# A change to a kernel

A Trainium2 kernel in raw Bass. Each change is traced through the code before it is run; then its result is given, and at the end why.

## The inputs

From the reference program:

~~~python
kernel_name = 'mk_gnn_resnorm_d2_gnn_r64_c28e3c'
~~~

The reference program's inputs, by name, type and shape:

~~~text
x: float32 [50000, 256]
src: int32 [12500]
dst: int32 [12500]
edge_attr_256: float32 [12500, 256]
L0_gnn_ln_w: float32 [256]
L0_gnn_ln_b: float32 [256]
L0_gnn_W1: float32 [256, 512]
L0_gnn_att_src1: float32 [8, 64]
L0_gnn_att_dst1: float32 [8, 64]
L0_gnn_b1: float32 [512]
L0_gnn_W2: float32 [512, 256]
L0_gnn_att_src2: float32 [1, 256]
L0_gnn_att_dst2: float32 [1, 256]
L0_gnn_b2: float32 [256]
L1_gnn_W1: float32 [256, 256]
L1_gnn_b1: float32 [256]
L1_gnn_W2: float32 [256, 256]
L1_gnn_b2: float32 [256]
L1_gnn_gamma: float32 [256]
L1_gnn_beta: float32 [256]
~~~

## The kernel

This version passes the check below. Parts that the changes do not touch are left out, as marked.

~~~python
from contextlib import ExitStack
import numpy as np
import concourse.bass as bass
from concourse import mybir
ALU = mybir.AluOpType
ACT = mybir.ActivationFunctionType
F32 = mybir.dt.float32
F32R = mybir.dt.float32r
BF16 = mybir.dt.bfloat16
I32 = mybir.dt.int32
AX_X = mybir.AxisListType.X
P = 128
# ... lines 13 to 19 left out
    def index(self, more=0):
        k = self.c + more
        if self.i is None:
            return k
        return self.i * self.per + k if k else self.i * self.per
    def slot(self, ring):
        return self.c % ring
# ... lines 27 to 32 left out
    def follows(self, k):
        return self.i is not None or self.c >= k
# ... lines 35 to 37 left out
    def at(self, item):
        return self[item.slot(len(self))]
    def count(self, item, inc=1):
        n = item.uses(len(self))
        return n if inc == 1 else n * inc
def apart(engine, k):
    engine.sem_inc(k.waits_passed[0], 1)
def done(instruction, sems, item, inc=1):
# ... lines 46 to 55 left out
def each_item(engine, items, per, *stages):
    def step(i, c):
        for lag, stage in enumerate(stages):
            if i is not None or 0 <= c - lag < items:
                stage(Item(i, c - lag, per))
    run(engine, items + len(stages) - 1, per, 2 * per, (items - 1) // per * per, step)
def each_item_lagged(engine, items, per, *stages):
    behind = max(lag for lag, _ in stages)
    def step(i, c):
        for lag, stage in stages:
            if i is not None or 0 <= c - lag < items:
                stage(Item(i, c - lag, per))
    run(engine, items + behind, per, (behind + 2 * per - 1) // per * per, (items - 1) // per * per, step)
class Shared:
    pass
def build(nc, x, src, dst, edge_attr, ln_w, ln_b, g_w1, att_src1, att_dst1, g_b1, g_w2, att_src2,
          att_dst2, g_b2, m_w1, m_b1, m_w2, m_b2, gamma, beta, out):
    N, D = x.shape
    (E,) = src.shape
    H, C = att_src1.shape
    HC = H * C
    KC = D // P
    MC = HC // P
    T = (E + P - 1) // P
    LAST = E - (T - 1) * P
    assert D == 256 and HC == 512 and LAST < P and T <= P
    ctx = ExitStack()
    k = Shared()
    k.N, k.D, k.E, k.H, k.C, k.HC, k.KC, k.MC, k.T, k.LAST = N, D, E, H, C, HC, KC, MC, T, LAST
    with ctx:
        def sb(name, shape, dt=F32):
            return ctx.enter_context(nc.sbuf_tensor(name, shape, dt))
        k.psum = [ctx.enter_context(nc.psum_tensor(f"bank{b}", [P, 512], F32)) for b in range(8)]
# ... lines 89 to 92 left out
        k.fix_dram = nc.dram_tensor("fix_dram", [T, P, D], F32).ap()
        k.fix1_dram = nc.dram_tensor("fix1_dram", [T, P, D], F32).ap()
        k.h2_dram = nc.dram_tensor("h2_dram", [N, D], F32).ap()
# ... lines 96 to 114 left out
        k.att2 = sb("att2", [P, 2, D])
        k.att2_const = sb("att2_const", [P, 1])
        k.src_idx = sb("src_idx", [P, T], I32)
        k.dst_idx = sb("dst_idx", [P, T], I32)
        k.last_idx = sb("last_idx", [P, T], I32)
# ... lines 120 to 129 left out
        k.terms2 = sb("terms2", [P, 3, T])
        prepare(nc, k, src, dst, ln_w, ln_b, g_w1, att_src1, att_dst1, g_b1, g_w2, att_src2,
                att_dst2, g_b2, m_w1, m_b1, m_w2, m_b2, gamma, beta)
        with ExitStack() as inner:
# ... lines 134 to 142 stand in the diff
        gine(nc, k, edge_attr, out)
def phase(nc, tag):
    ctx = ExitStack()
# ... lines 146 to 149 left out
    ctx.callback(clear)
    def sb(name, shape, dt=F32):
        return ctx.enter_context(nc.sbuf_tensor(f"{tag}_{name}", shape, dt))
    def sem(name, ring=1):
        new = Ring(nc.alloc_semaphore(f"{tag}_{name}_{j}") for j in range(ring))
        made.extend(new)
        return new
    return ctx, sb, sem
def prepare(nc, k, src, dst, ln_w, ln_b, g_w1, att_src1, att_dst1, g_b1, g_w2, att_src2, att_dst2,
            g_b2, m_w1, m_b1, m_w2, m_b2, gamma, beta):
    H, C, HC, D, KC, MC, T, E, LAST = k.H, k.C, k.HC, k.D, k.KC, k.MC, k.T, k.E, k.LAST
    NB = HC + 3 * D
    ctx, sb, sem = phase(nc, "prepare")
    with ctx:
# ... lines 164 to 172 left out
        prod = sb("prod", [P, HC])
# ... lines 174 to 183 left out
        block = ctx.enter_context(nc.Block())
# ... lines 185 to 240 left out
        def _(pool):
            nc.gpsimd.memset(rows[:, 0, :], 0)
            nc.gpsimd.memset(rows[:, 1:3, :], NO_NODE)
            nc.gpsimd.memset(rows[:, 3, :], NO_NODE).then_inc(tab_set[0], 1)
            nc.gpsimd.memset(k.ident[:, :], 0.0).then_inc(ident_set[0], 1)
            pool.wait_ge(ident_set[0], 1)
            nc.gpsimd.affine_select(out=k.ident[:, :], in_=k.ident[:, :], compare_op=ALU.not_equal,
                                    fill=1.0, base=0, pattern=[[-1, P]], channel_multiplier=1)\
                .then_inc(ident_set[0], 1)
            nc.gpsimd.memset(k.half[:, :], -0.5)
            nc.gpsimd.memset(k.eps[:, :], LN_EPS)
            nc.gpsimd.memset(k.ones3[:, :], 1.0).then_inc(ones_set[0], 1)
            nc.gpsimd.memset(k.prev_col[:, :], -1.0).then_inc(prev_set[0], 1)
# ... lines 254 to 309 left out
        def _(pe):
            pe.wait_ge(ident_set[0], 2)
            pe.wait_ge(dv[0], 5)
            for j in range(3):
                nc.tensor.transpose(k.psum[j][:, 0:T], idx_f[:, j, :], k.ident[0:T, 0:T])
            nc.tensor.transpose(k.psum[3][:, 0:T], rows_f[:, 1, :], k.ident[0:T, 0:T]).then_inc(tr_ps[0], 1)
            pe.wait_ge(dv[0], 7)
            for c in range(KC):
                last = nc.tensor.matmul(k.psum[4][:, :], lnb_cols[:, c, :], k.w1[:, c, :],
                                        start=(c == 0), stop=(c == KC - 1))
            last.then_inc(beta_ps[0], 1)
def norm_sums(dve, sums_done, item, data, stats):
    for r in range(data.shape[1]):
        last = dve.bn_stats(stats[:, r, :], data[:, r, :])
    last.then_inc(sums_done.at(item), 1)
def norm_mean(dve, k, sems, item, stats, mv):
    dve.wait_ge(sems[0].at(item), sems[0].count(item))
    apart(dve, k)
    for r in range(mv.shape[1]):
        last = dve.bn_aggr(mv[:, r, :], stats[:, r, :])
    last.then_inc(sems[1].at(item), 1)
def norm_stats(dve, k, sems, item, data, stats, mv):
    norm_sums(dve, sems[0], item, data, stats)
    norm_mean(dve, k, sems, item, stats, mv)
# ... lines 334 to 357 left out
def gat1_scores(nc, k, x):
    H, D, KC, T = k.H, k.D, k.KC, k.T
    PER = 4
    ctx, sb, sem = phase(nc, "gat1_scores")
    with ctx:
        idx_set, rows_in = sem("idx_set"), sem("rows_in", PER)
# ... lines 364 to 367 left out
        def ring(name, shape, dt=F32):
            return [sb(f"{name}{s}", shape, dt) for s in range(PER)]
        idx = [ring(f"idx_{n}", [P, 1], I32) for n in ("src", "dst")]
        rows, xn = ring("rows", [P, 2, D]), ring("xn", [P, 2, D])
        ht = ring("ht", [P, 2, KC, P])
        stats, mv, ve, rstd = ring("stats", [P, 2, 6]), ring("mv", [P, 2, 2]), ring("ve", [P, 2]), ring("rstd", [P, 2])
        turn_ps = k.psum[0:2]
        prod_ps = k.psum[2:4]
        block = ctx.enter_context(nc.Block())
# ... lines 377 to 401 left out
            def statistics(item):
                s = item.slot(PER)
                dve.wait_ge(rows_in.at(item), rows_in.count(item, 32))
                norm_stats(dve, k, (st_done, mv_done), item, rows[s], stats[s], mv[s])
# ... lines 406 to 443 left out
        def _(act):
            def copy_turned(item):
                s, b = item.slot(PER), item.slot(2)
                act.wait_ge(turned.at(item), turned.count(item))
                if item.follows(PER):
                    act.wait_ge(ht_out.at(item - PER), ht_out.count(item - PER, 16))
                    act.wait_ge(prods.at(item - PER), prods.count(item - PER))
                act.activation(ht[s][:, :, :, :].rearrange("p j c e -> p (j c e)"), turn_ps[b][:, :], ACT.Copy)\
                    .then_inc(ht_set.at(item), 1)
            each_item_lagged(act, T, PER, (0, copy_turned))
# ... lines 454 to 473 left out
        self.dve, self.sem, self.n = dve, sem, 0
# ... lines 475 to 480 left out
        T = k.T
# ... lines 482 to 491 left out
        T, lines = self.k.T, self.lines
# ... lines 493 to 513 left out
        k, T, lines = self.k, self.k.T, self.lines
# ... lines 515 to 523 left out
def gat1_softmax(nc, k):
    H, T = k.H, k.T
    HB = 4
    ctx, sb, sem = phase(nc, "gat1_softmax")
# ... lines 528 to 534 left out
        block = ctx.enter_context(nc.Block())
# ... lines 536 to 560 left out
        def _(pe):
            pe.wait_ge(raw_set[0], 1)
            for h in range(H):
                last = pe.transpose(k.psum[h // HB][0:T, h % HB * P:(h % HB + 1) * P], raw[:, 0, h, :], k.ident[:, :])
            last.then_inc(raw_turned[0], 1)
            seg.turn(pe, 2, (False, True))
            pe.wait_ge(link_sem[0], 2 + 2 * 4)
            for h in range(H):
                last = pe.transpose(k.psum[4 + h // HB][:, h % HB * P:h % HB * P + T], maxima[:, h, :], k.ident[0:T, 0:T])
            last.then_inc(maxima_turned[0], 1)
        @block.scalar
        def _(act):
            act.wait_ge(shifted[0], 1)
            for to, j in ((k.p1, 0), (k.ps1, 1)):
                act.activation(to[:, :, :].rearrange("p t h -> p h t"), raw[:, j, :, :], ACT.Exp).then_inc(exps_set[0], 1)
            act.wait_ge(exps_set[0], 2)
def same_and_carry(dve, item, k, dst_row, same, carry):
    at = bass.ds(item.index(), 1)
    dve.tensor_scalar(same, dst_row, k.dst_col[:, at], None, ALU.is_equal)
    return dve.tensor_scalar(carry, dst_row, k.prev_col[:, at], None, ALU.is_equal)
def gat1_messages(nc, k):
    H, C, HC, D, KC, MC, T = k.H, k.C, k.HC, k.D, k.KC, k.MC, k.T
    PER = 4
    ctx, sb, sem = phase(nc, "gat1_messages")
    with ctx:
# ... lines 586 to 588 left out
        sum_ps, sum_set, inv_set, zero_set, den_set = (
            sem("sum_ps"), sem("sum_set"), sem("inv_set"), sem("zero_set"), sem("den_set"))
        whole_set, scaled, y_set, exp_set, neg_set, elu_set = (
# ... lines 592 to 599 stand in the diff
        same, carry = (ring(n, [P, P], F32R) for n in ("same", "carry"))
        msg, sums = ring("msg", [P, HC + H]), ring("sums", [P, HC + H])
# ... lines 602 to 604 left out
        fix = ring("fix", [P, D])
        src_ps, dst_ps, psum_ps, turn_ps = k.psum[0:4]
        msum_ps, w2_ps = k.psum[4:6], k.psum[6:8]
        block = ctx.enter_context(nc.Block())
# ... lines 609 to 613 left out
        def _(sp):
# ... lines 615 to 626 left out
            def store(item):
                sp.wait_ge(fix_set.at(item), fix_set.count(item))
                sp.dma_start(k.fix_dram[bass.ds(item.index(), 1), :, :].rearrange("t p d -> (t p) d"),
                             fix[item.slot(PER)][:, :])\
                    .then_inc(fix_out.at(item), 16)
# ... lines 632 to 635 left out
        def _(pe):
# ... lines 637 to 658 left out
            def sum_up(item):
# ... lines 660 to 664 left out
                if item.follows(2):
                    pe.wait_ge(sum_set.at(item - 2), sum_set.count(item - 2))
# ... lines 667 to 670 left out
                if item.follows(1):
                    pe.wait_ge(sum_set.at(item - 1), sum_set.count(item - 1))
# ... lines 673 to 676 left out
            def second(item):
# ... lines 678 to 681 left out
                if item.follows(2):
                    pe.wait_ge(fix_set.at(item - 2), fix_set.count(item - 2))
# ... lines 684 to 689 left out
            each_item_lagged(pe, T, PER, (3, turn), (0, hidden), (3, second), (1, sum_up))
        @block.vector
# ... lines 692 to 698 stand in the diff
                dve.tensor_tensor(inv[s][:, :], sums[s][:, HC:HC + H], ps_t, ALU.add)\
# ... lines 700 to 705 stand in the diff
                dve.wait_ge(whole_set.at(item), whole_set.count(item))
                dve.wait_ge(inv_set.at(item), inv_set.count(item))
                dve.tensor_tensor(heads(y[s][:, :]), heads(y[s][:, :]), per_head(inv[s][:, :]), ALU.mult)\
                    .then_inc(scaled.at(item), 1)
                dve.wait_ge(scaled.at(item), scaled.count(item))
                dve.tensor_tensor(y[s][:, :], y[s][:, :], k.bias1[:, :], ALU.add)\
                    .then_inc(y_set.at(item), 1)
            def lo_of_elu(item):
# ... lines 714 to 720 left out
            def messages(item):
# ... lines 722 to 730 left out
                dve.tensor_copy(msg[s][:, HC:HC + H], p_t)
                dve.wait_ge(h_ps.at(item), h_ps.count(item))
                dve.tensor_tensor(heads(msg[s][:, 0:HC]), heads(src_ps[:, :]), per_head(p_t), ALU.mult)\
# ... lines 734 to 736 left out
                dve.tensor_tensor(heads(y[s][:, :]), heads(dst_ps[:, :]), per_head(ps_t), ALU.mult)\
                    .then_inc(own_set.at(item), 1)
            def elu(item):
                s = item.slot(PER)
# ... lines 741 to 747 stand in the diff
                s = item.slot(PER)
# ... lines 749 to 753 left out
            def lo_of_messages(item):
                s = item.slot(PER)
                pool.wait_ge(msg_hi_set.at(item), msg_hi_set.count(item))
                if item.follows(PER):
# ... lines 758 to 764 stand in the diff
                s = item.slot(PER)
# ... lines 766 to 770 left out
            def copy_sums(item):
# ... lines 772 to 776 left out
                act.activation(sums[s][:, HC:HC + H], psum_ps[:, 0:H], ACT.Copy)\
                    .then_inc(sum_set.at(item), 1)
# ... lines 779 to 795 left out
            def hi_of_messages(item):
# ... lines 797 to 800 left out
                act.activation(msg_hi[s][:, :], msg[s][:, 0:HC], ACT.Copy)\
                    .then_inc(msg_hi_set.at(item), 1)
            def copy_fix(item):
                s = item.slot(PER)
# ... lines 805 to 810 stand in the diff
                             (1, hi_of_messages), (4, copy_fix))
def dense(nc, k, x, out):
    N, D, HC, KC, MC = k.N, k.D, k.HC, k.KC, k.MC
    PER = 6
    R = 2
    G = R * P
    full = N // G
    rest = (N - full * G) // R
    groups = full + 1
    MH = MC // 2
    assert rest * R == N - full * G and 0 < rest < P
    ctx, sb, sem = phase(nc, "dense")
    with ctx:
        x_in = sem("x_in", PER)
        st = {n: tuple(sem(f"{n}_{m}") for m in ("st", "mv", "ve", "rstd", "shift")) for n in "xyvs"}
# ... lines 826 to 832 left out
        hid_ps, hid_hi_set, hid_set, mlp_ps, v_set, a_set, s_set, o_set, o_out = (
            sem("hid_ps"), sem("hid_hi_set"), sem("hid_set"), sem("mlp_ps"), sem("v_set"), sem("a_set"),
            sem("s_set"), sem("o_set"), sem("o_out", 3))
        def ring(name, slots, shape, dt=F32):
            return [sb(f"{name}{s}", shape, dt) for s in range(slots)]
# ... lines 838 to 842 left out
        elu = ring("elu", 2, [P, MC, R, P])
        elu_hi, elu_lo = (ring(n, 2, [P, MC, R, P], F32R) for n in ("elu_hi", "elu_lo"))
        stats = {n: ring(f"{n}_stats", 3, [P, R, 6]) for n in "xyvs"}
        mv = {n: ring(f"{n}_mv", 3, [P, R, 2]) for n in "xyvs"}
        ve, rstd, shift = ({n: ring(f"{n}_{m}", 3, [P, R]) for n in "xyvs"} for m in ("ve", "rstd", "shift"))
        xt_ps, zt_ps, h2_bank, hid_bank, mlp_bank = k.psum[0], k.psum[1], k.psum[4], k.psum[5], k.psum[6]
        h_bank = k.psum[2:4]
        block = ctx.enter_context(nc.Block())
# ... lines 851 to 1051 left out
        def _(dve):
# ... lines 1053 to 1095 left out
            def y_sums(item, p):
                dve.wait_ge(y_set.at(item), y_set.count(item))
                sums_of("y")(item, p)
            def make_v(item, p):
# ... lines 1100 to 1103 left out
                dve.scalar_tensor_tensor(flat(v[s], p), mlp_bank[0:p, :], 0.0, flat(y[s], p), ALU.max, ALU.add)\
                    .then_inc(v_set.at(item), 1)
            def v_sums(item, p):
                dve.wait_ge(v_set.at(item), v_set.count(item))
                sums_of("v")(item, p)
            def gain(item, p):
                s = item.slot(3)
                dve.wait_ge(st["v"][1].at(item), st["v"][1].count(item))
                for r in range(R):
                    last = dve.scalar_tensor_tensor(v[s][0:p, r, :], v[s][0:p, r, :], mv["v"][s][0:p, r, 0:1],
                                                    k.gamma[0:p, :], ALU.subtract, ALU.mult)
                last.then_inc(a_set.at(item), 1)
            def make_s(item, p):
                s = item.slot(3)
                dve.wait_ge(a_set.at(item), a_set.count(item))
                dve.wait_ge(st["v"][3].at(item), st["v"][3].count(item))
# ... lines 1120 to 1133 left out
            def s_sums(item, p):
                dve.wait_ge(s_set.at(item), s_set.count(item))
                sums_of("s")(item, p)
            each_group(dve, (0, x_sums), (5, lo_of_x1), (4, y_sums), (0, mean_of("x")), (4, mean_of("y")),
# ... lines 1138 to 1195 stand in the diff
    ctx, sb, sem = phase(nc, "gat2_scores")
# ... lines 1197 to 1216 stand in the diff
                                        in_offset=bass.IndirectOffsetOnAxis(idx[s][:, :], 0),
                                        bounds_check=k.N - 1, oob_is_err=True)\
                    .then_inc(rows_in.at(item), 16)
            each_item_lagged(pool, T, PER, (0, gather))
        @block.sync
        def _(sp):
            def store(item):
                sp.wait_ge(rows_in.at(item), rows_in.count(item, 16))
# ... lines 1225 to 1235 stand in the diff
                dve.tensor_tensor(prod[s][:, :], rows[s][:, :], k.att2[:, 0, :], ALU.mult)\
                    .then_inc(prod_set.at(item), 1)
            def add_up(item):
# ... lines 1239 to 1245 stand in the diff
    with ctx:
        link_sem, rows_turned, shifted, exps_set, exps_turned, tables_set = (
# ... lines 1248 to 1257 left out
        block = ctx.enter_context(nc.Block())
# ... lines 1259 to 1282 left out
        def _(act):
            act.wait_ge(shifted[0], 1)
            flat = score[:, :, :].rearrange("t j e -> t (j e)")
            act.activation(flat, flat, ACT.Exp).then_inc(exps_set[0], 1)
        @block.tensor
        def _(pe):
            for j in range(3):
                last = pe.transpose(k.psum[0][0:T, j * P:(j + 1) * P], k.terms2[:, j, :], k.ident[:, :])
            last.then_inc(rows_turned[0], 1)
            seg_sum.turn(pe, 1, (True,))
            seg_max.turn(pe, 2, (False, True))
            pe.wait_ge(exps_set[0], 1)
            for j in range(2):
                last = pe.transpose(k.psum[5][:, j * P:j * P + T], score[:, j, :], k.ident[0:T, 0:T])
            last.then_inc(exps_turned[0], 1)
def gat2_messages(nc, k):
    D, T = k.D, k.T
    PER = 4
    ctx, sb, sem = phase(nc, "gat2_messages")
    with ctx:
        last_idx_set, rows_in, same_set, msg_set = sem("last_idx_set"), sem("rows_in", PER), sem("same_set"), sem("msg_set")
        sum_ps, sum_set, zero_set = sem("sum_ps"), sem("sum_set"), sem("zero_set")
        den_set, inv_set, num_set, y_set = sem("den_set"), sem("inv_set"), sem("num_set"), sem("y_set")
        st = [sem(n) for n in ("st_done", "mv_done", "ve_done", "rs_done", "shift_done")]
        x1_set, x1_out, copy_out = sem("x1_set"), sem("x1_out", PER), sem("copy_out", PER)
        def ring(name, shape, dt=F32):
            return [sb(f"{name}{s}", shape, dt) for s in range(PER)]
        last_idx = ring("last_idx", [P, 1], I32)
        h2_src, x_own, fix = (ring(n, [P, D]) for n in ("h2_src", "x_own", "fix"))
        dst_row, same, carry = (ring(n, [P, P]) for n in ("dst_row", "same", "carry"))
        msg, sums = (ring(n, [P, D + 1]) for n in ("msg", "sums"))
        y = ring("y", [P, 1, D])
        stats, mv = ring("stats", [P, 1, 6]), ring("mv", [P, 1, 2])
        inv, ve, rstd, shift = (ring(n, [P, 1]) for n in ("inv", "ve", "rstd", "shift"))
        sum_bank = k.psum[0:2]
        block = ctx.enter_context(nc.Block())
        @block.sync
        def _(sp):
            def load(item):
# ... lines 1322 to 1327 left out
                for to, of in ((h2_src, k.h2_src_dram), (x_own, k.x_own_dram), (fix, k.fix_dram)):
                    sp.dma_start(to[s][:, :], of[t, :, :].rearrange("t p d -> (t p) d"))\
                        .then_inc(rows_in.at(item), 16)
                sp.dma_start(dst_row[s][:, :], k.dst_dram[t, :].broadcast_to([P, P]))\
                    .then_inc(rows_in.at(item), 16)
            def store(item):
# ... lines 1334 to 1338 left out
            for back in range(PER):
                sp.wait_ge(copy_out.at(Item(None, T - 1 - back, PER)), copy_out.count(Item(None, T - 1 - back, PER), 16))
        @block.gpsimd
        def _(pool):
            def norm(item):
                s = item.slot(PER)
                norm_rstd(pool, k, st[1:4], item, mv[s], ve[s][:, :], rstd[s][:, :])
            def scatter(item):
                s = item.slot(PER)
                if item.follows(PER):
                    pool.wait_ge(x1_out.at(item - PER), x1_out.count(item - PER, 16))
                pool.tensor_copy(last_idx[s][:, :], k.last_idx[:, bass.ds(item.index(), 1)])\
                    .then_inc(last_idx_set.at(item), 1)
                pool.wait_ge(last_idx_set.at(item), last_idx_set.count(item))
                pool.wait_ge(x1_set.at(item), x1_set.count(item))
                apart(pool, k)
                pool.indirect_dma_start(out=k.x1_dram[:, :], out_offset=bass.IndirectOffsetOnAxis(last_idx[s][:, :], 0),
# ... lines 1356 to 1362 stand in the diff
        def _(pe):
# ... lines 1364 to 1374 stand in the diff
        @block.scalar
        def _(act):
            def copy_sums(item):
                s, b = item.slot(PER), item.slot(2)
                act.wait_ge(sum_ps.at(item), sum_ps.count(item))
                if item.follows(PER):
                    act.wait_ge(num_set.at(item - PER), num_set.count(item - PER))
                act.activation(sums[s][:, :], sum_bank[b][:, 0:D + 1], ACT.Copy)\
                    .then_inc(sum_set.at(item), 1)
# ... lines 1384 to 1390 stand in the diff
                .then_inc(zero_set.at(Item(None, 0, 1)), 1)
            def messages(item):
                s = item.slot(PER)
                t = bass.ds(item.index(), 1)
                dve.wait_ge(rows_in.at(item), rows_in.count(item, 64))
                if item.follows(PER):
                    dve.wait_ge(sum_ps.at(item - PER), sum_ps.count(item - PER))
                same_and_carry(dve, item, k, dst_row[s][:, :], same[s][:, :], carry[s][:, :])\
                    .then_inc(same_set.at(item), 1)
# ... lines 1400 to 1406 stand in the diff
                if item.follows(PER):
                    dve.wait_ge(x1_out.at(item - PER), x1_out.count(item - PER, 16))
                    dve.wait_ge(copy_out.at(item - PER), copy_out.count(item - PER, 16))
                dve.tensor_tensor(inv[s][:, :], sums[s][:, D:D + 1], ps_t, ALU.add)\
# ... lines 1411 to 1432 stand in the diff
    ctx, sb, sem = phase(nc, "gine")
    with ctx:
        src_idx_set, last_idx_set = sem("src_idx_set"), sem("last_idx_set")
        src_in, own_in, same_set = sem("src_in", PER), sem("own_in", PER), sem("same_set")
        edge_set, msg_set, sum_ps, sum_set, zero_set = (
            sem("edge_set"), sem("msg_set"), sem("sum_ps"), sem("sum_set"), sem("zero_set"))
        z_set, z_turned, zt_set, hid_ps, hid_set, mlp_ps = (
            sem("z_set"), sem("z_turned"), sem("zt_set"), sem("hid_ps"), sem("hid_set"), sem("mlp_ps"))
        v_set, a_set, b_set, s_set, o_set, o_out = (
            sem("v_set"), sem("a_set"), sem("b_set"), sem("s_set"), sem("o_set"), sem("o_out", PER))
        st_v = [sem(f"v_{n}") for n in ("st", "mv", "ve", "rstd")]
        st_s = [sem(f"s_{n}") for n in ("st", "mv", "ve", "rstd", "shift")]
        def ring(name, shape, dt=F32):
            return [sb(f"{name}{s}", shape, dt) for s in range(PER)]
        src_idx, last_idx = ring("src_idx", [P, 1], I32), ring("last_idx", [P, 1], I32)
        x1_src, attr, x1_own, x1b, sums, z = (
            ring(n, [P, D]) for n in ("x1_src", "attr", "x1_own", "x1b", "sums", "z"))
        dst_row, same, carry = (ring(n, [P, P]) for n in ("dst_row", "same", "carry"))
        zt, hid = ring("zt", [P, KC, P]), ring("hid", [P, KC, P])
        v = ring("v", [P, 1, D])
        v_stats, s_stats = ring("v_stats", [P, 1, 6]), ring("s_stats", [P, 1, 6])
        v_mv, s_mv = ring("v_mv", [P, 1, 2]), ring("s_mv", [P, 1, 2])
        v_ve, v_rstd, s_ve, s_rstd, s_shift = (
            ring(n, [P, 1]) for n in ("v_ve", "v_rstd", "s_ve", "s_rstd", "s_shift"))
        sum_bank, turn_bank, hid_bank, mlp_bank = k.psum[0:2], k.psum[2:4], k.psum[4:6], k.psum[6:8]
        block = ctx.enter_context(nc.Block())
        @block.sync
        def _(sp):
            def load(item):
                s = item.slot(PER)
                t = bass.ds(item.index(), 1)
                if item.follows(PER):
# ... lines 1465 to 1467 left out
                    sp.wait_ge(v_set.at(item - PER), v_set.count(item - PER))
                n = LAST if item.i is None and item.c == T - 1 else P
                sp.dma_start(attr[s][0:n, :], edge_attr[bass.ds(item.index() * P, n), :])\
# ... lines 1471 to 1473 left out
                sp.dma_start(dst_row[s][:, :], k.dst_dram[t, :].broadcast_to([P, P]))\
                    .then_inc(own_in.at(item), 16)
            each_item_lagged(sp, T, PER, (0, load))
        @block.gpsimd
        def _(pool):
# ... lines 1479 to 1488 stand in the diff
                                        in_offset=bass.IndirectOffsetOnAxis(src_idx[s][:, :], 0),
                                        bounds_check=k.N - 1, oob_is_err=True)\
                    .then_inc(src_in.at(item), 16)
            def v_norm(item):
                s = item.slot(PER)
                norm_rstd(pool, k, st_v[1:4], item, v_mv[s], v_ve[s][:, :], v_rstd[s][:, :])
            def s_norm(item):
                s = item.slot(PER)
# ... lines 1497 to 1506 stand in the diff
                pool.indirect_dma_start(out=out[:, :], out_offset=bass.IndirectOffsetOnAxis(last_idx[s][:, :], 0),
                                        in_=v[s][:, 0, :], in_offset=None, bounds_check=k.N - 1,
                                        oob_is_err=False)\
                    .then_inc(o_out.at(item), 16)
            each_item_lagged(pool, T, PER, (0, gather), (6, s_norm), (7, scatter), (5, v_norm))
            for back in range(PER):
                pool.wait_ge(o_out.at(Item(None, T - 1 - back, PER)), o_out.count(Item(None, T - 1 - back, PER), 16))
        @block.tensor
        def _(pe):
# ... lines 1516 to 1521 left out
                    last = pe.transpose(turn_bank[b][:, c * P:(c + 1) * P], z[s][:, c * P:(c + 1) * P], k.ident[:, :])
                last.then_inc(z_turned.at(item), 1)
# ... lines 1524 to 1534 stand in the diff
                s, b = item.slot(PER), item.slot(2)
                pe.wait_ge(hid_set.at(item), hid_set.count(item))
                if item.follows(2):
                    pe.wait_ge(v_set.at(item - 2), v_set.count(item - 2))
# ... lines 1539 to 1556 left out
        def _(act):
# ... lines 1558 to 1564 left out
            def norm_out(item):
                s = item.slot(PER)
                norm_on_act(act, st_s[4], item, v[s], s_rstd[s], s_shift[s], v[s]).then_inc(o_set.at(item), 1)
            def copy_sums(item):
# ... lines 1569 to 1572 left out
                act.activation(sums[s][:, :], sum_bank[b][:, 0:D], ACT.Copy)\
                    .then_inc(sum_set.at(item), 1)
            def messages(item):
# ... lines 1576 to 1586 left out
            each_item_lagged(act, T, PER, (2, copy_turned), (5, norm_out), (1, copy_sums), (0, messages), (2, hidden))
        @block.vector
# ... lines 1589 to 1594 stand in the diff
                if item.follows(PER):
                    dve.wait_ge(sum_ps.at(item - PER), sum_ps.count(item - PER))
                same_and_carry(dve, item, k, dst_row[s][:, :], same[s][:, :], carry[s][:, :])\
                    .then_inc(same_set.at(item), 1)
                dve.wait_ge(src_in.at(item), src_in.count(item, 16))
                dve.tensor_tensor(x1_src[s][:, :], x1_src[s][:, :], attr[s][:, :], ALU.add)\
                    .then_inc(edge_set.at(item), 1)
            def sum_own(item):
                s = item.slot(PER)
                dve.wait_ge(sum_set.at(item), sum_set.count(item))
                if item.follows(PER):
                    dve.wait_ge(z_turned.at(item - PER), z_turned.count(item - PER))
                dve.tensor_tensor(z[s][:, :], sums[s][:, :], x1_own[s][:, :], ALU.add)\
                    .then_inc(z_set.at(item), 1)
            def make_v(item):
                s, b = item.slot(PER), item.slot(2)
                dve.wait_ge(mlp_ps.at(item), mlp_ps.count(item))
                if item.follows(PER):
# ... lines 1613 to 1622 stand in the diff
                    .then_inc(a_set.at(item), 1)
            def make_s(item):
                s = item.slot(PER)
                dve.wait_ge(a_set.at(item), a_set.count(item))
                dve.wait_ge(b_set.at(item), b_set.count(item))
                dve.wait_ge(st_v[3].at(item), st_v[3].count(item))
# ... lines 1629 to 1640 stand in the diff
def kernel(**inputs):
# ... lines 1642 to 1655 left out
~~~

## The check

Each version is built for the chip and then run in the instruction-level simulator with its race detector on. The run must end, and the outputs must be finite and agree with the reference within bounds. A version can fail by a data race, a semaphore race, a deadlock, NaN or inf, wrong values, a read of memory that it has not written, or a refusal by the build. The simulator fills memory that was never written with NaN and refuses most reads of bytes that still belong to an earlier tile.

## Change 1, to the kernel above

~~~diff
--- before.py
+++ after.py
@@ -134,9 +134,8 @@
             k.terms1 = inner.enter_context(nc.sbuf_tensor("terms1", [P, T, 2, 2 * H], F32))
             gat1_scores(nc, k, x)
             gat1_softmax(nc, k)
+        dense(nc, k, x, out)
         gat1_messages(nc, k)
-        dense(nc, k, x, out)
-        gat2_replace(nc, k)
         gat2_scores(nc, k)
         gat2_softmax(nc, k)
         gat2_messages(nc, k)
@@ -592,8 +591,10 @@
             sem("whole_set"), sem("scaled"), sem("y_set"), sem("exp_set"), sem("neg_set"), sem("elu_set"))
         turned, et_hi_set, et_lo_set, fix_ps, fix_set, fix_out = (
             sem("turned"), sem("et_hi_set"), sem("et_lo_set"), sem("fix_ps"), sem("fix_set"), sem("fix_out", PER))
+        last_idx_set, rows_out = sem("last_idx_set"), sem("rows_out", PER)
         def ring(name, shape, dt=F32):
             return [sb(f"{name}{s}", shape, dt) for s in range(PER)]
+        last_idx = ring("last_idx", [P, 1], I32)
         ht = ring("ht", [P, 2, KC, P])
         ht_hi, ht_lo = (ring(n, [P, 2, KC, P], F32R) for n in ("ht_hi", "ht_lo"))
         dst_row = ring("dst_row", [P, P])
@@ -692,7 +693,7 @@
         def _(dve):
             dve.memset(sums[PER - 1][:, :], 0.0)\
                 .then_inc(zero_set.at(Item(None, 0, 1)), 1)
-            def divide(item):
+            def whole(item):
                 s = item.slot(PER)
                 ps_t = k.ps1[:, bass.ds(item.index(), 1), :].rearrange("p t h -> p (t h)")
                 dve.wait_ge(sum_set.at(item), sum_set.count(item))
@@ -700,6 +701,8 @@
                     .then_inc(den_set.at(item), 1)
                 dve.tensor_tensor(y[s][:, :], y[s][:, :], sums[s][:, 0:HC], ALU.add)\
                     .then_inc(whole_set.at(item), 1)
+            def divide(item):
+                s = item.slot(PER)
                 dve.wait_ge(den_set.at(item), den_set.count(item))
                 dve.reciprocal(inv[s][:, :], inv[s][:, :])\
                     .then_inc(inv_set.at(item), 1)
@@ -741,7 +744,7 @@
                 dve.wait_ge(neg_set.at(item), neg_set.count(item))
                 dve.scalar_tensor_tensor(y[s][:, :], neg[s][:, :], -1.0, y[s][:, :], ALU.mult, ALU.max)\
                     .then_inc(elu_set.at(item), 1)
-            each_item_lagged(dve, T, PER, (2, divide), (3, lo_of_elu), (0, messages), (2, elu))
+            each_item_lagged(dve, T, PER, (2, whole), (3, lo_of_elu), (2, divide), (0, messages), (2, elu))
         @block.gpsimd
         def _(pool):
             def lo_of_rows(item):
@@ -758,7 +761,22 @@
                     pool.wait_ge(sum_ps.at(item - PER), sum_ps.count(item - PER))
                 pool.tensor_tensor(msg_lo[s][:, :], msg[s][:, 0:HC], msg_hi[s][:, :].bitcast(F32), ALU.subtract)\
                     .then_inc(msg_lo_set.at(item), 1)
-            each_item_lagged(pool, T, PER, (0, lo_of_rows), (1, lo_of_messages))
+            def scatter(item):
+                s = item.slot(PER)
+                if item.follows(PER):
+                    pool.wait_ge(rows_out.at(item - PER), rows_out.count(item - PER, 16))
+                pool.tensor_copy(last_idx[s][:, :], k.last_idx[:, bass.ds(item.index(), 1)])\
+                    .then_inc(last_idx_set.at(item), 1)
+                pool.wait_ge(last_idx_set.at(item), last_idx_set.count(item))
+                pool.wait_ge(fix_set.at(item), fix_set.count(item))
+                apart(pool, k)
+                pool.indirect_dma_start(out=k.h2_dram[:, :], out_offset=bass.IndirectOffsetOnAxis(last_idx[s][:, :], 0),
+                                        in_=fix[s][:, :], in_offset=None, bounds_check=k.N - 1,
+                                        oob_is_err=False)\
+                    .then_inc(rows_out.at(item), 16)
+            each_item_lagged(pool, T, PER, (5, scatter), (0, lo_of_rows), (1, lo_of_messages))
+            for back in range(PER):
+                pool.wait_ge(rows_out.at(Item(None, T - 1 - back, PER)), rows_out.count(Item(None, T - 1 - back, PER), 16))
         @block.scalar
         def _(act):
             def hi_of_rows(item):
@@ -805,6 +823,7 @@
                 act.wait_ge(fix_ps.at(item), fix_ps.count(item))
                 if item.follows(PER):
                     act.wait_ge(fix_out.at(item - PER), fix_out.count(item - PER, 16))
+                    act.wait_ge(rows_out.at(item - PER), rows_out.count(item - PER, 16))
                 act.activation(fix[s][:, :], w2_ps[item.slot(2)][:, 0:D], ACT.Copy)\
                     .then_inc(fix_set.at(item), 1)
             each_item_lagged(act, T, PER, (3, copy_sums), (4, hi_of_elu), (0, hi_of_rows), (3, negative),
@@ -1138,58 +1157,6 @@
                        (6, make_v), (1, lo_of_x), (6, v_sums), (2, elu_half(0)), (6, mean_of("v")),
                        (7, shift_of("s")), (0, shift_of("x")), (4, shift_of("y")), (6, gain), (2, elu_half(1)),
                        (6, make_s), (5, lo_of_hidden), (6, s_sums), (6, mean_of("s")))
-def gat2_replace(nc, k):
-    D, T = k.D, k.T
-    PER = 2
-    ctx, sb, sem = phase(nc, "gat2_replace")
-    with ctx:
-        fix_in, idx_set, fix_out = sem("fix_in", 2), sem("idx_set"), sem("fix_out", 2)
-        prod_set, term_set = sem("prod_set"), sem("term_set")
-        fix = [sb(f"fix{s}", [P, D]) for s in range(2)]
-        idx = [sb(f"idx{s}", [P, 1], I32) for s in range(2)]
-        prod = [sb(f"prod{s}", [P, 2, D]) for s in range(2)]
-        block = ctx.enter_context(nc.Block())
-        @block.sync
-        def _(sp):
-            def body(item):
-                s = item.slot(2)
-                if item.follows(2):
-                    sp.wait_ge(fix_out.at(item - 2), fix_out.count(item - 2, 16))
-                if item.follows(2):
-                    sp.wait_ge(prod_set.at(item - 2), prod_set.count(item - 2))
-                sp.dma_start(fix[s][:, :], k.fix_dram[bass.ds(item.index(), 1), :, :].rearrange("t p d -> (t p) d"))\
-                    .then_inc(fix_in.at(item), 16)
-            each_item(sp, T, PER, body)
-        @block.gpsimd
-        def _(pool):
-            def body(item):
-                s = item.slot(2)
-                if item.follows(2):
-                    pool.wait_ge(fix_out.at(item - 2), fix_out.count(item - 2, 16))
-                pool.tensor_copy(idx[s][:, :], k.last_idx[:, bass.ds(item.index(), 1)])\
-                    .then_inc(idx_set.at(item), 1)
-                pool.wait_ge(idx_set.at(item), idx_set.count(item))
-                pool.wait_ge(fix_in.at(item), fix_in.count(item, 16))
-                apart(pool, k)
-                pool.indirect_dma_start(out=k.h2_dram[:, :], out_offset=bass.IndirectOffsetOnAxis(idx[s][:, :], 0),
-                                             in_=fix[s][:, :], in_offset=None, bounds_check=k.N - 1,
-                                             oob_is_err=False)\
-                    .then_inc(fix_out.at(item), 16)
-            each_item(pool, T, PER, body)
-            for back in range(2):
-                pool.wait_ge(fix_out.at(Item(None, T - 1 - back, PER)), fix_out.count(Item(None, T - 1 - back, PER), 16))
-        @block.vector
-        def _(dve):
-            def body(item):
-                s = item.slot(2)
-                dve.wait_ge(fix_in.at(item), fix_in.count(item, 16))
-                row = fix[s][:, :].unsqueeze(1).broadcast_to([P, 2, D])
-                dve.tensor_tensor(prod[s][:, :, :], row, k.att2[:, :, :], ALU.mult)\
-                    .then_inc(prod_set.at(item), 1)
-                dve.wait_ge(prod_set.at(item), prod_set.count(item))
-                dve.tensor_reduce(k.terms2[:, 1:3, bass.ds(item.index(), 1)], prod[s][:, :, :], AX_X, ALU.add)\
-                    .then_inc(term_set.at(item), 1)
-            each_item(dve, T, PER, body)
 def gat2_scores(nc, k):
     D, T = k.D, k.T
     PER = 4
@@ -1197,20 +1164,20 @@
     with ctx:
         rows_in, rows_out = sem("rows_in", PER), sem("rows_out", PER)
         idx_set, prod_set, term_set = sem("idx_set"), sem("prod_set"), sem("term_set")
+        fix_in, own_prod_set, own_term_set = sem("fix_in", PER), sem("own_prod_set"), sem("own_term_set")
         rows = [sb(f"rows{s}", [P, D]) for s in range(PER)]
         idx = [sb(f"idx{s}", [P, 1], I32) for s in range(PER)]
         prod = [sb(f"prod{s}", [P, D]) for s in range(PER)]
+        fix = [sb(f"fix{s}", [P, D]) for s in range(PER)]
+        own_prod = [sb(f"own_prod{s}", [P, 2, D]) for s in range(PER)]
         block = ctx.enter_context(nc.Block())
         @block.gpsimd
         def _(pool):
             def gather(item):
                 s = item.slot(PER)
                 if item.follows(PER):
-                    pool.wait_ge(rows_in.at(item - PER), rows_in.count(item - PER, 16))
                     pool.wait_ge(prod_set.at(item - PER), prod_set.count(item - PER))
                     pool.wait_ge(rows_out.at(item - PER), rows_out.count(item - PER, 16))
-                pool.tensor_copy(idx[s][:, :], k.src_idx[:, bass.ds(item.index(), 1)])\
-                    .then_inc(idx_set.at(item), 1)
                 pool.wait_ge(idx_set.at(item), idx_set.count(item))
                 apart(pool, k)
                 pool.indirect_dma_start(out=rows[s][:, :], out_offset=None, in_=k.h2_dram[:, :],
@@ -1225,11 +1192,33 @@
                 sp.dma_start(k.h2_src_dram[bass.ds(item.index(), 1), :, :].rearrange("t p d -> (t p) d"),
                              rows[item.slot(PER)][:, :])\
                     .then_inc(rows_out.at(item), 16)
-            each_item_lagged(sp, T, PER, (0, store))
+            def load_fix(item):
+                if item.follows(PER):
+                    sp.wait_ge(own_prod_set.at(item - PER), own_prod_set.count(item - PER))
+                sp.dma_start(fix[item.slot(PER)][:, :],
+                             k.fix_dram[bass.ds(item.index(), 1), :, :].rearrange("t p d -> (t p) d"))\
+                    .then_inc(fix_in.at(item), 16)
+            each_item_lagged(sp, T, PER, (0, load_fix), (2, store))
             for back in range(PER):
                 sp.wait_ge(rows_out.at(Item(None, T - 1 - back, PER)), rows_out.count(Item(None, T - 1 - back, PER), 16))
         @block.vector
         def _(dve):
+            def index(item):
+                if item.follows(PER):
+                    dve.wait_ge(rows_in.at(item - PER), rows_in.count(item - PER, 16))
+                dve.tensor_copy(idx[item.slot(PER)][:, :], k.src_idx[:, bass.ds(item.index(), 1)])\
+                    .then_inc(idx_set.at(item), 1)
+            def multiply_own(item):
+                s = item.slot(PER)
+                dve.wait_ge(fix_in.at(item), fix_in.count(item, 16))
+                row = fix[s][:, :].unsqueeze(1).broadcast_to([P, 2, D])
+                dve.tensor_tensor(own_prod[s][:, :, :], row, k.att2[:, :, :], ALU.mult)\
+                    .then_inc(own_prod_set.at(item), 1)
+            def add_up_own(item):
+                dve.wait_ge(own_prod_set.at(item), own_prod_set.count(item))
+                dve.tensor_reduce(k.terms2[:, 1:3, bass.ds(item.index(), 1)], own_prod[item.slot(PER)][:, :, :],
+                                  AX_X, ALU.add)\
+                    .then_inc(own_term_set.at(item), 1)
             def multiply(item):
                 s = item.slot(PER)
                 dve.wait_ge(rows_in.at(item), rows_in.count(item, 16))
@@ -1239,7 +1228,7 @@
                 dve.wait_ge(prod_set.at(item), prod_set.count(item))
                 dve.tensor_reduce(k.terms2[:, 0, bass.ds(item.index(), 1)], prod[item.slot(PER)][:, :], AX_X, ALU.add)\
                     .then_inc(term_set.at(item), 1)
-            each_item_lagged(dve, T, PER, (0, multiply), (1, add_up))
+            each_item_lagged(dve, T, PER, (0, index), (2, multiply_own), (3, multiply), (2, add_up_own), (3, add_up))
 def gat2_softmax(nc, k):
     T = k.T
     ctx, sb, sem = phase(nc, "gat2_softmax")
@@ -1356,7 +1345,7 @@
                                         in_=y[s][:, 0, :], in_offset=None, bounds_check=k.N - 1,
                                         oob_is_err=False)\
                     .then_inc(x1_out.at(item), 16)
-            each_item_lagged(pool, T, PER, (0, norm), (2, scatter))
+            each_item_lagged(pool, T, PER, (0, norm), (1, scatter))
             for back in range(PER):
                 pool.wait_ge(x1_out.at(Item(None, T - 1 - back, PER)), x1_out.count(Item(None, T - 1 - back, PER), 16))
         @block.tensor
@@ -1364,11 +1353,13 @@
             def sum_up(item):
                 s, b = item.slot(PER), item.slot(2)
                 pe.wait_ge(msg_set.at(item), msg_set.count(item))
+                if item.follows(2):
+                    pe.wait_ge(sum_set.at(item - 2), sum_set.count(item - 2))
+                pe.matmul(sum_bank[b][:, 0:D + 1], same[s][:, :], msg[s][:, :], start=True, stop=False)
                 if not item.follows(1):
                     pe.wait_ge(zero_set[0], 1)
                 if item.follows(1):
                     pe.wait_ge(sum_set.at(item - 1), sum_set.count(item - 1))
-                pe.matmul(sum_bank[b][:, 0:D + 1], same[s][:, :], msg[s][:, :], start=True, stop=False)
                 pe.matmul(sum_bank[b][:, 0:D + 1], carry[s][:, :], sums[(s + PER - 1) % PER][:, :], start=False, stop=True)\
                     .then_inc(sum_ps.at(item), 1)
             each_item_lagged(pe, T, PER, (0, sum_up))
@@ -1384,7 +1375,7 @@
             def norm_out(item):
                 s = item.slot(PER)
                 norm_on_act(act, st[4], item, y[s], rstd[s], shift[s], y[s]).then_inc(x1_set.at(item), 1)
-            each_item_lagged(act, T, PER, (0, copy_sums), (2, norm_out))
+            each_item_lagged(act, T, PER, (0, copy_sums), (3, norm_out))
         @block.vector
         def _(dve):
             dve.memset(sums[PER - 1][:, :], 0.0)\
@@ -1400,7 +1391,7 @@
                 dve.tensor_copy(msg[s][:, D:D + 1], k.p2[:, t])
                 dve.tensor_scalar(msg[s][:, 0:D], h2_src[s][:, :], k.p2[:, t], None, ALU.mult)\
                     .then_inc(msg_set.at(item), 1)
-            def divide(item):
+            def whole(item):
                 s = item.slot(PER)
                 ps_t = k.ps2[:, bass.ds(item.index(), 1)]
                 dve.wait_ge(sum_set.at(item), sum_set.count(item))
@@ -1411,22 +1402,28 @@
                     .then_inc(den_set.at(item), 1)
                 dve.scalar_tensor_tensor(y[s][:, 0, :], fix[s][:, :], ps_t, sums[s][:, 0:D], ALU.mult, ALU.add)\
                     .then_inc(num_set.at(item), 1)
+            def invert(item):
+                s = item.slot(PER)
                 dve.wait_ge(den_set.at(item), den_set.count(item))
                 dve.reciprocal(inv[s][:, :], inv[s][:, :])\
                     .then_inc(inv_set.at(item), 1)
+            def residual(item):
+                s = item.slot(PER)
                 dve.wait_ge(num_set.at(item), num_set.count(item))
                 dve.wait_ge(inv_set.at(item), inv_set.count(item))
                 dve.scalar_tensor_tensor(y[s][:, 0, :], y[s][:, 0, :], inv[s][:, 0:1], x_own[s][:, :],
                                          ALU.mult, ALU.add)\
                     .then_inc(y_set.at(item), 1)
-            def statistics(item):
-                s = item.slot(PER)
+            def y_sums(item):
                 dve.wait_ge(y_set.at(item), y_set.count(item))
-                norm_stats(dve, k, (st[0], st[1]), item, y[s], stats[s], mv[s])
+                norm_sums(dve, st[0], item, y[item.slot(PER)], stats[item.slot(PER)])
+            def y_mean(item):
+                norm_mean(dve, k, st[0:2], item, stats[item.slot(PER)], mv[item.slot(PER)])
             def shift_of(item):
                 s = item.slot(PER)
                 norm_shift(dve, st[3:5], item, mv[s], rstd[s][:, :], shift[s][:, :])
-            each_item_lagged(dve, T, PER, (0, messages), (1, divide), (1, statistics), (2, shift_of))
+            each_item_lagged(dve, T, PER, (1, whole), (0, messages), (1, invert), (2, y_sums), (1, residual), (2, y_mean),
+                             (3, shift_of))
 def gine(nc, k, edge_attr, out):
     D, KC, HC, T, E, LAST = k.D, k.KC, k.HC, k.T, k.E, k.LAST
     PER = 6
@@ -1479,10 +1476,7 @@
             def gather(item):
                 s = item.slot(PER)
                 if item.follows(PER):
-                    pool.wait_ge(src_in.at(item - PER), src_in.count(item - PER, 16))
                     pool.wait_ge(sum_ps.at(item - PER), sum_ps.count(item - PER))
-                pool.tensor_copy(src_idx[s][:, :], k.src_idx[:, bass.ds(item.index(), 1)])\
-                    .then_inc(src_idx_set.at(item), 1)
                 pool.wait_ge(src_idx_set.at(item), src_idx_set.count(item))
                 apart(pool, k)
                 pool.indirect_dma_start(out=x1_src[s][:, :], out_offset=None, in_=k.x1_dram[:, :],
@@ -1497,10 +1491,6 @@
                 norm_rstd(pool, k, st_s[1:4], item, s_mv[s], s_ve[s][:, :], s_rstd[s][:, :])
             def scatter(item):
                 s = item.slot(PER)
-                if item.follows(PER):
-                    pool.wait_ge(o_out.at(item - PER), o_out.count(item - PER, 16))
-                pool.tensor_copy(last_idx[s][:, :], k.last_idx[:, bass.ds(item.index(), 1)])\
-                    .then_inc(last_idx_set.at(item), 1)
                 pool.wait_ge(last_idx_set.at(item), last_idx_set.count(item))
                 pool.wait_ge(o_set.at(item), o_set.count(item))
                 apart(pool, k)
@@ -1524,11 +1514,13 @@
             def sum_up(item):
                 s, b = item.slot(PER), item.slot(2)
                 pe.wait_ge(msg_set.at(item), msg_set.count(item))
+                if item.follows(2):
+                    pe.wait_ge(sum_set.at(item - 2), sum_set.count(item - 2))
+                pe.matmul(sum_bank[b][:, 0:D], same[s][:, :], x1_src[s][:, :], start=True, stop=False)
                 if not item.follows(1):
                     pe.wait_ge(zero_set[0], 1)
                 if item.follows(1):
                     pe.wait_ge(sum_set.at(item - 1), sum_set.count(item - 1))
-                pe.matmul(sum_bank[b][:, 0:D], same[s][:, :], x1_src[s][:, :], start=True, stop=False)
                 pe.matmul(sum_bank[b][:, 0:D], carry[s][:, :], sums[(s + PER - 1) % PER][:, :], start=False, stop=True)\
                     .then_inc(sum_ps.at(item), 1)
             def mlp_out(item):
@@ -1589,6 +1581,16 @@
         def _(dve):
             dve.memset(sums[PER - 1][:, :], 0.0)\
                 .then_inc(zero_set.at(Item(None, 0, 1)), 1)
+            def index_src(item):
+                if item.follows(PER):
+                    dve.wait_ge(src_in.at(item - PER), src_in.count(item - PER, 16))
+                dve.tensor_copy(src_idx[item.slot(PER)][:, :], k.src_idx[:, bass.ds(item.index(), 1)])\
+                    .then_inc(src_idx_set.at(item), 1)
+            def index_last(item):
+                if item.follows(PER):
+                    dve.wait_ge(o_out.at(item - PER), o_out.count(item - PER, 16))
+                dve.tensor_copy(last_idx[item.slot(PER)][:, :], k.last_idx[:, bass.ds(item.index(), 1)])\
+                    .then_inc(last_idx_set.at(item), 1)
             def front(item):
                 s = item.slot(PER)
                 dve.wait_ge(own_in.at(item), own_in.count(item, 48))
@@ -1613,10 +1615,15 @@
                     dve.wait_ge(o_out.at(item - PER), o_out.count(item - PER, 16))
                 dve.scalar_tensor_tensor(v[s][:, 0, :], mlp_bank[b][:, 0:D], 0.0, x1_own[s][:, :], ALU.max, ALU.add)\
                     .then_inc(v_set.at(item), 1)
-                dve.wait_ge(v_set.at(item), v_set.count(item))
-                norm_stats(dve, k, (st_v[0], st_v[1]), item, v[s], v_stats[s], v_mv[s])
                 dve.tensor_tensor(x1b[s][:, :], x1_own[s][:, :], k.beta[:, :], ALU.add)\
                     .then_inc(b_set.at(item), 1)
+            def v_sums(item):
+                dve.wait_ge(v_set.at(item), v_set.count(item))
+                norm_sums(dve, st_v[0], item, v[item.slot(PER)], v_stats[item.slot(PER)])
+            def v_mean(item):
+                norm_mean(dve, k, st_v[0:2], item, v_stats[item.slot(PER)], v_mv[item.slot(PER)])
+            def gain(item):
+                s = item.slot(PER)
                 dve.wait_ge(st_v[1].at(item), st_v[1].count(item))
                 dve.scalar_tensor_tensor(v[s][:, 0, :], v[s][:, 0, :], v_mv[s][:, 0, 0:1], k.gamma[:, :],
                                          ALU.subtract, ALU.mult)\
@@ -1629,12 +1636,16 @@
                 dve.scalar_tensor_tensor(v[s][:, 0, :], v[s][:, 0, :], v_rstd[s][:, 0:1], x1b[s][:, :],
                                          ALU.mult, ALU.add)\
                     .then_inc(s_set.at(item), 1)
+            def s_sums(item):
                 dve.wait_ge(s_set.at(item), s_set.count(item))
-                norm_stats(dve, k, (st_s[0], st_s[1]), item, v[s], s_stats[s], s_mv[s])
+                norm_sums(dve, st_s[0], item, v[item.slot(PER)], s_stats[item.slot(PER)])
+            def s_mean(item):
+                norm_mean(dve, k, st_s[0:2], item, s_stats[item.slot(PER)], s_mv[item.slot(PER)])
             def shift(item):
                 s = item.slot(PER)
                 norm_shift(dve, st_s[3:5], item, s_mv[s], s_rstd[s][:, :], s_shift[s][:, :])
-            each_item_lagged(dve, T, PER, (0, front), (4, make_s), (1, sum_own), (3, make_v), (4, shift))
+            each_item_lagged(dve, T, PER, (7, gain), (3, front), (7, make_s), (4, sum_own), (7, s_sums), (6, make_v),
+                             (7, s_mean), (6, v_sums), (8, shift), (0, index_src), (8, index_last), (6, v_mean))
 _INS = ["x", "src", "dst", "edge_attr_256", "L0_gnn_ln_w", "L0_gnn_ln_b", "L0_gnn_W1", "L0_gnn_att_src1",
         "L0_gnn_att_dst1", "L0_gnn_b1", "L0_gnn_W2", "L0_gnn_att_src2", "L0_gnn_att_dst2", "L0_gnn_b2",
         "L1_gnn_W1", "L1_gnn_b1", "L1_gnn_W2", "L1_gnn_b2", "L1_gnn_gamma", "L1_gnn_beta"]
~~~

### Trace

1. Hunks in diff order.
- Driver: `dense` moves ahead of `gat1_messages`; `gat2_replace` goes.
- `gat1_messages`: new `last_idx_set`, `rows_out`, ring `last_idx`; DVE `divide` split into `whole` and `divide`; pool `scatter` at lag 5 into `h2_dram`; `copy_fix` also waits `rows_out`.
- `gat2_scores`: `fix`, `own_prod`, three new semaphores; `idx` copy moves from pool to DVE; SP gains `load_fix`, with `store` at lag 2.
- `gat2_messages`: scatter lag 2 to 1; first matmul hoisted above the carry wait; `norm_out` lag 2 to 3; DVE split into seven stages.
- `gine`: both index copies move to DVE; first matmul hoisted; `make_v` and `make_s` split; a new twelve-stage DVE order.

2. Does `dense` need anything from `gat1_messages`? The removed phase scattered `fix` over `h2_dram` after `dense`; now `scatter` in `gat1_messages` does so, still after `dense`. `fix_dram` is read only in later phases (`load_fix`, then `gat2_messages`). The body of `dense` is largely left out. Nothing printed shows a dependence, and `terms1` is released before either call, as it was.

3. Who protects `fix[s]` in `gat1_messages`? `scatter` waits `fix_set`, then its DMA reads `fix[s]`. `copy_fix` for item 4 waits `fix_out` and `rows_out` of item 0, both at 16, before overwriting slot 0. `last_idx[0]` is rewritten for item 4 only after `rows_out` of item 0. The pool ends by waiting for the last four `rows_out`, so the later gather of `h2_dram` finds the scatters landed; the Trainium skill says that only the full completion increment shows that the data has landed. Closed.

4. Can pool `scatter` starve `gat1_messages`? At pool step c, `scatter(c-5)` precedes `lo_of_rows(c)`. It needs `copy_fix(c-5)` at ACT step c-1, whose `hi_of_rows(c-1)` needs no pool work beyond step c-1. It also needs DVE step c-2 and PE step c-2, whose low parts come from pool steps up to c-2. No cycle in the printed lines. In `whole`/`divide`, `s` is redefined and `ps_t` is used only in `whole`.

5. `gat2_scores`: DVE `index(4)` waits `rows_in` of item 0, so the gather has finished with `idx[0]`. `gather(4)` waits `prod_set(0)` and `rows_out(0)`; each follows `rows_in(0)`, so the removed pool wait is covered. `load_fix(4)` waits `own_prod_set(0)`. `terms2[:, 1:3, t]` and `terms2[:, 0, t]` are separate columns. DVE step c runs `index(c)`, which needs `gather(c-4)`, which needs `prod_set(c-8)` from DVE step c-5: no cycle. The new buffers add 4·1024 + 4·2048 = 12288 bytes per partition in a phase holding about 8 KiB of rings.

6. `gat2_messages`: does `norm_out` at lag 3 still agree with its neighbours? DVE `shift_of(c-3)` is at step c, and ACT `norm_out(c-3)` follows `copy_sums(c)`. `copy_sums(c)` needs `messages(c)`, early in DVE step c, before `shift_of(c-3)`. Good there. Pool `norm(c)` needs `y_mean(c)` at DVE step c+2, then `scatter(c-1)` needs `shift_of(c-1)`, also at DVE step c+2 and after that `y_mean`. Good. SP `store` takes the normalised rows; its lag stands in lines left out, so whether it still falls behind the next loads is not decided.

7. Hoisted matmuls: bank b is reopened with `start=True` only after `sum_set(item - 2)`, so the ACT read of that bank is over; the carry matmul still waits `sum_set(item - 1)`. The two accumulation groups use alternating banks. Closed.

8. `gine`, index copies: `index_src(6)` waits `src_in(0)`; `index_last(6)` waits `o_out(0)`. Each protects the index tile of slot 0. Closed for data; the order needs tracing.

9. `gine`, stage order. ACT's unchanged line is `(2, copy_turned), (5, norm_out), (1, copy_sums), (0, messages), (2, hidden)`. DVE now runs `(7, gain), (3, front), (7, make_s), (4, sum_own), ... (8, shift), ...`. Can `sum_own` be waiting on an ACT instruction that is queued behind a `norm_out` needing a later `shift`?
- DVE step 8: `front(5)`, then `sum_own(4)`, with `dve.wait_ge(sum_set.at(item), sum_set.count(item))`, that is `sum_set` ≥ 5. `shift(0)` comes later in the same step, at lag 8.
- The fifth `sum_set` increment is `copy_sums(4)`, at ACT step 5.
- ACT step 5 runs `copy_turned(3)`, then `norm_out(0)`, then `copy_sums(4)`. `norm_out(0)` calls `norm_on_act(act, st_s[4], item, v[s], s_rstd[s], s_shift[s], v[s])`; it consumes `s_shift` through `st_s[4]`, the `shift` semaphore.
- `st_s[4]` for item 0 is raised by `norm_shift(dve, st_s[3:5], ...)` inside `shift(0)`, DVE step 8, behind `sum_own(4)`.

10. Is there another way round? Only `copy_sums` increments `sum_set`, and each engine issues its waits in program order. The Trainium skill describes the ScalarE and VectorE queues as strict FIFO, so neither `shift(0)` nor `copy_sums(4)` can overtake. The body of `norm_on_act` is left out, but reading `s_shift` without its semaphore would be useless. In the old order, `sum_own(c-1)` needed ACT step c, whose `norm_out(c-5)` needed `shift(c-5)` at DVE step c-1, one step earlier: no cycle. The new order delays `sum_own` by three steps but `shift` by four, which loses that one step. For general d, `sum_own(d-4)` waits on ACT step d-3, where `norm_out(d-8)` waits on `shift(d-8)` at DVE step d. The cycle needs only T ≥ 5; `T = (E + P - 1) // P` with E = 12500 and P = 128 is 98.

11. Forecast: the earlier phases show no fault in their printed lines. In `gine`, DVE stands at `sum_own(4)` and ACT at `norm_out(0)`, each waiting for the other on every schedule. That circular wait is met before any output could be compared.

Verdict before the run: it deadlocks (chance of passing: 5 in 100).

### Result

The version deadlocked.

~~~text
DeadlockException: Deadlock detected!
simulate(): machine quiescent with 22 timeline(s) still parked — deadlock:
  core 0 I-11245: parked on SemWait { wait: SyncWait { sync_type: semaphore, id: 129, ant_name: Some("gine_b_set_0"), wait_mode: sem_ge_reg, wait_value: None, wait_reg: Some("SP_tmp_11240") }, receive_overhead_ns: 0 }
  core 0 I-11403: parked on SemWait { wait: SyncWait { sync_type: semaphore, id: 143, ant_name: Some("gine_s_mv_0"), wait_mode: sem_ge_imm, wait_value: Some(2), wait_reg: None }, receive_overhead_ns: 35 }
  core 0 I-11984: parked on SemWait { wait: SyncWait { sync_type: semaphore, id: 121, ant_name: Some("gine_z_set_0"), wait_mode: sem_ge_imm, wait_value: Some(5), wait_reg: None }, receive_overhead_ns: 12 }
  core 0 I-12397: parked on SemWait { wait: SyncWait { sync_type: semaphore, id: 146, ant_name: Some("gine_s_shift_0"), wait_mode: sem_ge_imm, wait_value: Some(1), wait_reg: None }, receive_overhead_ns: 8 }
[cut]
~~~

## Trying a fix

Steps 9 and 10 found it: `gine_s_shift_0` ≥ 1 is ACT in `norm_out(0)`, and `gine_z_set_0` ≥ 5 awaits `sum_own(4)`. DVE's own wait is in the cut part. `norm_out` needs lag 6, restoring the lost step and keeping the new DVE order.

~~~diff
--- before.py
+++ after.py
@@ -1577,5 +1577,5 @@
                 act.activation(hid[s][:, :, :].rearrange("p c e -> p (c e)"), hid_bank[b][:, 0:D], ACT.Relu)\
                     .then_inc(hid_set.at(item), 1)
-            each_item_lagged(act, T, PER, (2, copy_turned), (5, norm_out), (1, copy_sums), (0, messages), (2, hidden))
+            each_item_lagged(act, T, PER, (2, copy_turned), (6, norm_out), (1, copy_sums), (0, messages), (2, hidden))
         @block.vector
         def _(dve):
~~~

`sum_own(d-4)` now needs ACT step d-3, where `norm_out(d-9)` needs `shift(d-9)` from DVE step d-1. `scatter(d-9)`, before the `v_norm(d-7)` that `make_s(d-7)` needs, also rests on that step. `make_v` still waits `o_out` before reusing `v`, and ACT's prologue stays 12 steps. The left-out PE order and a race hidden until now are the remaining risks; both look small. Chance of passing: 88 in 100.

The patched version passed the check.

The run confirms that the cycle in `gine` is gone and that no second fault shows; the patched version was not run on a chip. The patch cures the fault and keeps every part of the change. It places `norm_out` of each item one ACT step later. "`norm_out` needs lag 6" is too strict: by the printed order, `(1, copy_sums)` ahead of `(5, norm_out)` would also break the cycle. No run tested that order, or another hunk alone.

## Why change 1 failed

Before the change, lags 1 and 4 put `shift(0)` at DVE step 4, one step before `sum_own(4)` at step 5, so `norm_out(0)` could pass and let `copy_sums(4)` run.

The deciding rule is the one that step 10 used: each engine's stream is in order, and a wait holds back what follows. A chip would hang too, since the Trainium skill's page on debugging hangs names unsatisfiable semaphore waits as a cause.

The trace in hindsight. Step 9 decided it, and step 10 ruled out a way round; both hold when recounted. Step 9 took from the left-out `norm_on_act` and `norm_shift` that `st_s[4]` is waited on and raised there; the message's wait on `gine_s_shift_0` bears out the first, and the pass of the patched version fits both. Step 2 rested on the left-out body of `dense`, and step 6 on the left-out lag of `store`. The pass, with only the lag of `norm_out` in `gine` changed, settles both doubts for the simulator; step 6 named no second fault.

To carry over. When stage lags or stage order change on an engine, write the item numbers into its list and into the lists of the engines it waits on, and follow each wait by hand. A stage must not wait, directly or through other engines, for something its own engine runs only later, in the same step or in a later one. A stage placed later in the list does no harm where the item needed was handled in an earlier step, as `shift(d-9)` is in the patched version.
